# A change to a kernel

A Trainium2 kernel in raw Bass. Each change is traced through the code before it is run; then its result is given, and at the end why.

## The inputs

From the reference program:

~~~python
kernel_name = 'mk_decoder_postln_d4_seqx_r8_9e5bbc'
~~~

The reference program's inputs, by name, type and shape:

~~~text
x: float32 [4, 256, 256]
ctx_2048: float32 [4, 256, 256]
itok_BxS_13_99985: int32 [4, 256]
L0_attn_norm_scale: float32 [256]
L0_attn_split_scale: float32 [256]
L0_attn_Wq: float32 [256, 256]
L0_attn_Wk: float32 [128, 256]
L0_attn_Wv: float32 [128, 256]
L0_attn_Wo: float32 [256, 256]
L0_xattn_W_fc: float32 [256, 256]
L0_xattn_b_fc: float32 [256]
L0_xattn_W_q: float32 [256, 256]
L0_xattn_b_q: float32 [256]
L0_xattn_W_k: float32 [256, 256]
L0_xattn_b_k: float32 [256]
L0_xattn_W_v: float32 [256, 256, 1, 1]
L0_xattn_b_v: float32 [256]
L0_ffn_SU_ug: float32 [256]
L0_ffn_SU_dp: float32 [1024]
L0_ffn_Wscale_ug: float32 [2048]
L0_ffn_Wscale_dp: float32 [256]
L0_ffn_W_up: float32 [1024, 256]
L0_ffn_W_gate: float32 [1024, 256]
L0_ffn_W_down: float32 [256, 1024]
L1_attn_Wq: float32 [256, 256]
L1_attn_Wk: float32 [256, 256]
L1_attn_Wv: float32 [256, 256]
L1_attn_Wo: float32 [256, 256]
L1_xattn_Wh: float32 [2, 128, 128]
L1_xattn_wg_w: float32 [256, 256]
L1_xattn_wo_w: float32 [256, 256]
L1_xattn_gn_gamma: float32 [256]
L1_xattn_gn_beta: float32 [256]
L1_ffn_w1: float32 [1024, 256]
L1_ffn_b1: float32 [1024]
L1_ffn_w2: float32 [256, 1024]
L1_ffn_b2: float32 [256]
L2_attn_norm_w: float32 [256]
L2_attn_W_skip: float32 [256, 512]
L2_attn_W_in: float32 [256, 512]
L2_attn_conv_w: float32 [4, 1, 512]
L2_attn_conv_b: float32 [512]
L2_attn_W_delta_1: float32 [512, 128]
L2_attn_W_delta_2: float32 [128, 512]
L2_attn_b_delta_2: float32 [512]
L2_attn_W_B: float32 [512, 16]
L2_attn_W_C: float32 [512, 16]
L2_attn_A_log: float32 [512, 16]
L2_attn_W_D: float32 [512]
L2_attn_W_out: float32 [512, 256]
L2_xattn_Wq: float32 [256, 256]
L2_xattn_bq: float32 [256]
L2_xattn_Wkv: float32 [256, 512]
L2_xattn_bkv: float32 [512]
L2_xattn_Wp: float32 [256, 256]
L2_xattn_bp: float32 [256]
L2_ffn_gate_w: float32 [8, 256]
L2_ffn_w_up: float32 [704, 256]
L2_ffn_w_gate: float32 [704, 256]
L2_ffn_w_down: float32 [256, 704]
L2_ffn_up_A: float32 [8, 16, 256]
L2_ffn_up_B: float32 [8, 704, 16]
L2_ffn_gate_A: float32 [8, 16, 256]
L2_ffn_gate_B: float32 [8, 704, 16]
L2_ffn_down_A: float32 [8, 16, 704]
L2_ffn_down_B: float32 [8, 256, 16]
L3_attn_W_qkv: float32 [256, 768]
L3_attn_b_qkv: float32 [768]
L3_attn_W_out: float32 [256, 256]
L3_attn_b_out: float32 [256]
L3_ffn_gate_weight: float32 [64, 256]
L3_ffn_w_gate: float32 [64, 256, 96]
L3_ffn_w_up: float32 [64, 256, 96]
L3_ffn_w_down: float32 [64, 96, 256]
~~~

## The kernel

This version passes the check below. Parts that the changes do not touch are left out, as marked.

~~~python
from contextlib import ExitStack
import math
import numpy as np
import concourse.bass as bass
from concourse import mybir
from concourse.alu_op_type import AluOpType as ALU
ACT = mybir.ActivationFunctionType
F32 = mybir.dt.float32
BF16 = mybir.dt.bfloat16
I32 = mybir.dt.int32
AX = mybir.AxisListType
P = 128
B, S, D = 4, 256, 256
T = B * S
TILES = T // P
DC = D // P
HALF = 512
HALVES = T // HALF
NEG_BIG = -1.0e30
ROUND = 1.5 * 2.0 ** 23
LOG_255 = math.log(255.0)
# ... lines 22 to 38 left out
    heads = 2
# ... lines 40 to 123 left out
        self.nc, self.ctx = nc, ctx
# ... lines 125 to 127 left out
    def sem(self, name):
        if name not in self.sems:
            self.sems[name] = self.ctx.enter_context(self.nc.semaphore(name))
            self.base[name] = 0
        return self.sems[name]
# ... lines 133 to 142 left out
    def sb(self, ctx, name, shape, dt=F32):
        return ctx.enter_context(self.nc.sbuf_tensor(name, shape, dt))
def attention_rings(k, ctx, label, turned=3):
# ... lines 146 to 155 left out
        def _(pe):
            for g in range(n):
                if before is not None:
                    before[0](pe, g)
                if g >= 8:
                    if by_scalar(g - 8):
                        pe.wait_ge(by_act, a0 + acts(g - 8) + 1)
                    else:
                        pe.wait_ge(by_dve, d0 + g - 8 - acts(g - 8) + 1)
                for out, lhsT, rhs, start, stop, turn in products(g, k.bank(g % 8)):
                    last = nc.tensor.matmul(out, lhsT, rhs, start=start, stop=stop, is_transpose=turn,
                                            skip_group_check=True)
                last.then_inc(filled, 1)
        @block.scalar
        def _(act):
            if before is not None:
                before[1](act)
            for g in filter(by_scalar, range(n)):
                act.wait_ge(filled, f0 + g + 1)
                evacuate(g, k.bank(g % 8), nc.scalar, True).then_inc(by_act, 1)
            if on_act is not None:
                on_act(act)
        @block.vector
        def _(dve):
            if before is not None:
                before[2](dve)
            if on_dve is not None:
                on_dve(dve)
            for g in (g for g in range(n) if not by_scalar(g)):
                dve.wait_ge(filled, f0 + g + 1)
                evacuate(g, k.bank(g % 8), nc.vector, False).then_inc(by_dve, 1)
        if on_sync is not None:
            @block.sync
            def _(sp):
                on_sync(sp)
        if on_pool is not None:
            @block.gpsimd
            def _(pool):
                on_pool(pool)
# ... lines 195 to 201 left out
def scaled(nc, on_act, out, in_, scale, bias=None):
    if on_act:
        return nc.scalar.activation(out, in_, ACT.Identity, bias=0.0 if bias is None else bias, scale=scale)
# ... lines 205 to 209 left out
        return nc.scalar.activation(out, in_, ACT.Identity, bias=bias)
# ... lines 211 to 213 left out
        return nc.scalar.activation(out, in_, ACT.Relu, bias=bias)
# ... lines 215 to 227 left out
def turned(k, src):
# ... lines 229 to 236 left out
def layernorm_in(k, label, products, extras=(), times=1.0, out_scale=None, rows=None, eps=1e-5, turned_out=None):
# ... lines 238 to 250 left out
    with nc.Block(label) as block:
# ... lines 252 to 271 left out
        def _(dve):
            for i in range(TILES + 2):
# ... lines 274 to 277 left out
                if i < TILES:
# ... lines 279 to 286 left out
                    if out_scale is not None:
                        add = nc.vector.scalar_tensor_tensor(r, bank, out_scale(i), src, ALU.mult, ALU.add)
                    elif residual:
                        add = nc.vector.scalar_tensor_tensor(r, src, times, bank, ALU.mult, ALU.add)
                    else:
                        add = nc.vector.tensor_copy(r, bank)
# ... lines 293 to 327 left out
        def _(act):
            for i in range(TILES):
                act.wait_ge(rows_turned, t0 + i + 1)
                turned_out(i, k.bank(4 + i % 4)).then_inc(turned_taken, 1)
        if store is not None:
            @block.sync
            def _(sp):
                for i in range(TILES):
                    sp.wait_ge(norm_done, n0 + i + 1)
                    sp.dma_start(store[i], rows[:, i, :]).then_inc(k.sem("stored"), 16)
                sp.wait_ge(k.sem("stored"), 16 * TILES)
# ... lines 339 to 341 left out
def attention(k, label, units, per_row, scores, values, ends, n_act=3, n_of=4, row_banks=1,
# ... lines 343 to 346 left out
    s_ready, mx_ready, exp_done, turned_, by_act, by_dve, added, row_done, row_copied, row_turned = (
        k.sem(s) for s in names)
    s0, m0, e0, t0, pa0, pd0, v0, r0, rc0, rt0 = (k.at(s) for s in names)
    mx, probs, probsT = k.mx, k.probs, k.probsT
# ... lines 351 to 358 left out
    with nc.Block(label) as block:
# ... lines 360 to 407 left out
        def _(dve):
            def end_row(row):
# ... lines 410 to 413 left out
                ends(dve, row, row_bank(row)).then_inc(row_done, 1)
            for i in range(units + 3):
# ... lines 416 to 422 left out
                if 2 <= i < units + 2 and not on_act(i - 2):
                    u = i - 2
                    dve.wait_ge(turned_, t0 + u + 1)
                    if u >= 3:
                        dve.wait_ge(added, v0 + u - 2)
                    nc.vector.tensor_copy(*turned_probs(u)).then_inc(by_dve, 1)
                if i >= 3 and (i - 2) % per_row == 0:
                    row = (i - 3) // per_row
                    dve.wait_ge(added, v0 + (row + 1) * per_row)
# ... lines 432 to 442 left out
        def _(act):
            for i in range(units + 2):
                if i < units:
                    act.wait_ge(mx_ready, m0 + i + 1)
                    if i >= 4:
                        act.wait_ge(turned_, t0 + i - 3)
# ... lines 449 to 453 left out
                if i >= 2 and on_act(i - 2):
                    u = i - 2
                    act.wait_ge(turned_, t0 + u + 1)
                    if u >= 3:
                        act.wait_ge(added, v0 + u - 2)
                    nc.scalar.activation(*turned_probs(u), ACT.Copy).then_inc(by_act, 1)
# ... lines 460 to 466 left out
    row, pair = divmod(u, pairs)
    b, qt = divmod(row, S // P)
    return b, qt, pair
def head_sums_divided(k, heads, hd, out, first=0, slot=None):
# ... lines 471 to 486 left out
        def _(act):
            for i in range(TILES // 2):
                last = nc.scalar.activation(dst[:, i, :], src[:, i, :], ACT.Square, accum_out=k.ssq[:, i:i + 1])
            last.then_inc(k.sem("half_squared"), 1)
            act.wait_ge(k.sem("factors_ready"), k.at("factors_ready") + 1)
            for i in range(TILES // 2):
                nc.scalar.activation(dst[:, i, :], src[:, i, :], ACT.Copy, scale=k.inv[:, i:i + 1])
        @block.vector
        def _(dve):
            for i in range(TILES // 2, TILES):
                last = nc.vector.tensor_tensor_reduce(
                    out=dst[:, i, :], in0=src[:, i, :], in1=src[:, i, :], scale=1.0, scalar=0.0,
                    op0=ALU.mult, op1=ALU.add, accum_out=k.ssq[:, i:i + 1])
            k.link(dve, "dve_step", last)
            dve.wait_ge(k.sem("half_squared"), k.at("half_squared") + 1)
            finish(dve)
            nc.vector.engine_nop().then_inc(k.sem("factors_ready"), 1)
            for i in range(TILES // 2, TILES):
                nc.vector.tensor_scalar(dst[:, i, :], src[:, i, :], k.inv[:, i:i + 1], None, ALU.mult)
        @block.gpsimd
        def _(pool):
            pool.wait_ge(k.sem("power_base"), k.at("power_base") + 1)
            nc.gpsimd.tensor_tensor(k.powered[:, :], k.inv[:, :], k.powers[:, :], ALU.pow)\
                .then_inc(k.sem("power_done"), 1)
# ... lines 511 to 517 left out
def l0_attn(k, w):
    nc, heads, hd = k.nc, 4, 64
    wq, wk, wv, wo = (w(n, DC) for n in ("wq", "wk", "wv", "wo"))
    norm, split = w("norm"), w("split")
    with ExitStack() as ctx:
# ... lines 523 to 530 left out
        scale = k.sb(ctx, "l0_scale", [P, DC])
# ... lines 532 to 534 left out
            k.link(dve, "dve_step", nc.vector.tensor_tensor(scale[:, :], norm, split, ALU.mult))
            power(k, dve, nc.vector.tensor_scalar(k.inv[:, :], k.ssq[:, :], 1.0 / D, None, ALU.mult))
            k.link(dve, "dve_step", nc.vector.tensor_scalar(k.inv[:, :], k.powered[:, :], 1e-8, None, ALU.add))
# ... lines 538 to 557 left out
        def scores(u):
# ... lines 559 to 572 left out
        def _(dve):
            steps(dve)
def swiglu(k, label, n, products, out, gate_scale=lambda g: 1.0, up_scale=lambda g: 1.0, first=None, mask=None,
# ... lines 576 to 580 left out
    with nc.Block(label) as block:
        @block.tensor
        def _(pe):
            for g in range(n):
                if g >= 4:
                    pe.wait_ge(gated_ready, d0 + g - 3)
                for out_, lhsT, rhs, start, stop in products(g, k.bank(2 * (g % 4)), k.bank(2 * (g % 4) + 1)):
                    last = nc.tensor.matmul(out_, lhsT, rhs, start=start, stop=stop, skip_group_check=True)
                last.then_inc(ready, 1)
        @block.scalar
        def _(act):
            for g in range(n):
                act.wait_ge(ready, g0 + g + 1)
                if g >= 4:
                    act.wait_ge(gated_ready, d0 + g - 3)
                nc.scalar.activation(k.gated[:, g % 4, :], k.bank(2 * (g % 4)), ACT.Silu,
                                     scale=gate_scale(g)).then_inc(silu_ready, 1)
        @block.vector
        def _(dve):
            if first is not None:
                first(dve)
            for g in range(n):
                dve.wait_ge(silu_ready, s0 + g + 1)
                nc.vector.scalar_tensor_tensor(out(g), k.bank(2 * (g % 4) + 1), up_scale(g), k.gated[:, g % 4, :],
                                               ALU.mult, ALU.mult).then_inc(gated_ready, 1)
                if mask is not None:
                    dve.wait_ge(gated_ready, d0 + g + 1)
                    nc.vector.tensor_tensor(out(g), out(g), mask(g), ALU.mult)
        if on_sync is not None:
            @block.sync
            def _(sp):
                on_sync(sp)
# ... lines 613 to 619 left out
        last = scaled(k.nc, on_act, out[:, parity, c, cols], bank, k.half_heads[:, parity:parity + 1],
                      bias[:, parity, c:c + 1])
    return last
def attention16(k, label, q, kk, v1, out, mask=None):
    nc, hd, heads = k.nc, 16, 16
    quads, per_row, pairs = 4 * TILES, 4, 8 * TILES
    turn_back, mx, probs, probsT = k.XT, k.mx, k.probs, k.probsT
    names = ("scores_ready", "max_ready", "exp_done", "probs_turned", "probsT_by_act", "probsT_by_dve",
             "values_added", "row_done", "row_copied", "row_turned")
    s_ready, mx_ready, exp_done, turned_, by_act, by_dve, added, row_done, row_copied, row_turned = (
        k.sem(s) for s in names)
# ... lines 631 to 648 left out
    with nc.Block(f"{label}_attention") as block:
        @block.tensor
        def _(pe):
# ... lines 652 to 669 left out
            def turn(p):
# ... lines 671 to 678 left out
                last.then_inc(turned_, 1)
            def add_values(i):
# ... lines 681 to 683 left out
                if four == 0 and row >= 2:
                    pe.wait_ge(row_done, r0 + row - 1)
# ... lines 686 to 692 left out
                last.then_inc(added, 1)
# ... lines 694 to 713 left out
        def _(dve):
            def end_row(row):
                dve.wait_ge(row_turned, rt0 + row + 1)
                if row:
                    dve.wait_ge(row_done, r0 + row)
                ends(dve, row, row_bank(row)).then_inc(row_done, 1)
            for p in range(pairs + 6):
# ... lines 721 to 726 left out
                if 2 <= p < pairs + 2 and not on_act(p - 2):
                    dve.wait_ge(turned_, t0 + p - 1)
                    if p >= 6:
                        dve.wait_ge(added, v0 + (p - 2) // 2 - 1)
                    nc.vector.tensor_copy(*turned_probs(p - 2)).then_inc(by_dve, 1)
                if p >= 13 and p % 8 == 5:
                    row = p // 8 - 1
                    dve.wait_ge(added, v0 + (row + 1) * per_row)
# ... lines 735 to 741 left out
        def _(act):
            for p in range(pairs + 2):
                if p < pairs:
                    act.wait_ge(mx_ready, m0 + p + 1)
                    if p >= 4:
                        act.wait_ge(turned_, t0 + p - 3)
# ... lines 748 to 752 left out
                if p >= 2 and on_act(p - 2):
                    act.wait_ge(turned_, t0 + p - 1)
                    if p >= 6:
                        act.wait_ge(added, v0 + (p - 2) // 2 - 1)
                    nc.scalar.activation(*turned_probs(p - 2), ACT.Copy).then_inc(by_act, 1)
# ... lines 758 to 760 left out
def l0_xattn(k, w):
    nc, heads, hd = k.nc, 16, 16
# ... lines 763 to 853 left out
def l1_attn(k, w):
    nc = k.nc
    wqk, wv, wo = w("wqk", DC), w("wv", DC), w("wo", DC)
    with ExitStack() as ctx:
# ... lines 858 to 878 left out
        def scores(b):
# ... lines 880 to 892 left out
def l1_xattn(k, w):
    nc, heads = k.nc, 2
# ... lines 895 to 897 left out
    with ExitStack() as ctx:
# ... lines 899 to 920 left out
        def scores(g, bank):
# ... lines 922 to 930 left out
            k.link(dve, "dve_step", nc.vector.tensor_tensor(flat, flat, m, ALU.mult))
            k.link(dve, "dve_step", nc.vector.scalar_tensor_tensor(flat, flat, -1.0, flat, ALU.mult, ALU.max))
# ... lines 933 to 938 left out
        def with_gamma(i, bank):
            for c in range(DC):
                last = nc.scalar.activation(yT[:, c, i * P:(i + 1) * P], bank[:, c * P:(c + 1) * P], ACT.Identity,
                                            scale=gamma[:, c:c + 1], bias=beta[:, c:c + 1])
# ... lines 943 to 949 left out
def quantise_rows(k, label, src, width, weights_mean, qrows, alpha):
    nc = k.nc
    s = k.qstat
    squared, added, taken = (k.sem(n) for n in ("rows_squared", "rows_scaled", "rows_rounded"))
# ... lines 954 to 957 left out
    with nc.Block(label) as block:
        @block.scalar
        def _(act):
            for i in range(TILES):
                ins = nc.scalar.activation(k.squares[:, :width], src[:, i, :], ACT.Square, accum_out=k.ssq[:, i:i + 1])
                if i + 1 < TILES:
                    k.link(act, "act_step", ins)
            ins.then_inc(squared, 1)
            for i in filter(by_act, range(TILES)):
                act.wait_ge(added, d0 + i + 1)
                nc.scalar.activation(qrows[:, i, :], k.wide[:, i % 2, :width], ACT.Copy, bias=-ROUND).then_inc(taken, 1)
        @block.vector
        def _(dve):
# ... lines 971 to 976 left out
            k.link(dve, "dve_step", nc.vector.tensor_scalar(s[:, 1, :], k.powered[:, :], width ** -0.5, None, ALU.mult))
            k.link(dve, "dve_step", nc.vector.tensor_tensor(s[:, 2, :], s[:, 0, :], s[:, 1, :], ALU.mult))
            k.link(dve, "dve_step", nc.vector.tensor_scalar(s[:, 2, :], s[:, 2, :], 1e-5, None, ALU.max))
            k.link(dve, "dve_step", nc.vector.reciprocal(s[:, 3, :], s[:, 2, :]))
            k.link(dve, "dve_step", nc.vector.tensor_scalar(s[:, 3, :], s[:, 3, :], 127.0, None, ALU.mult))
            k.link(dve, "dve_step", nc.vector.tensor_tensor(s[:, 3, :], s[:, 3, :], s[:, 1, :], ALU.mult))
            k.link(dve, "dve_step", nc.vector.tensor_scalar(alpha[:, :], s[:, 2, :], weights_mean, 1.0 / 127,
                                                            ALU.mult, ALU.mult))
            for i in range(TILES):
# ... lines 986 to 990 left out
                nc.vector.tensor_scalar(k.wide[:, i % 2, :width], src[:, i, :], s[:, 3, i:i + 1], ROUND,
                                        ALU.mult, ALU.add).then_inc(added, 1)
                if not by_act(i):
                    dve.wait_ge(added, d0 + i + 1)
# ... lines 995 to 997 left out
        def _(pool):
            pool.wait_ge(k.sem("power_base"), k.at("power_base") + 1)
            nc.gpsimd.tensor_tensor(k.powered[:, :], k.inv[:, :], k.powers[:, :], ALU.pow)\
                .then_inc(k.sem("power_done"), 1)
# ... lines 1002 to 1007 left out
def l1_ffn(k, w):
# ... lines 1009 to 1011 left out
    with ExitStack() as ctx:
        sign1 = k.sb(ctx, "l1f_sign1", [P, DC, inter], BF16)
        sign2 = k.sb(ctx, "l1f_sign2", [P, chunks, D], BF16)
        means, sums = k.sb(ctx, "l1f_means", [P, 2]), k.sb(ctx, "l1f_sums", [P, 2])
# ... lines 1016 to 1023 left out
            def _(act):
                nc.scalar.activation(sign1[:, :, :], w1, ACT.Sign)
                nc.scalar.activation(sign2[:, :, :], w2, ACT.Sign)
            @block.vector
            def _(dve):
                for n, wn in enumerate((w1, w2)):
                    nc.vector.tensor_reduce(sums[:, n:n + 1], wn, AX.XY, ALU.add, apply_absolute_value=True)
# ... lines 1031 to 1043 left out
        def first(g, bank):
# ... lines 1045 to 1061 left out
def l3_attn(k, w):
    nc, heads, hd = k.nc, 16, 16
# ... lines 1064 to 1094 left out
def l3_xattn(k, w):
    nc, experts, per_expert = k.nc, 4, 12500 // 4
    with ExitStack() as ctx:
# ... lines 1098 to 1110 left out
                k.link(dve, "dve_step", nc.vector.tensor_tensor(own[:, e, :], own[:, e, :], own[:, e + 1, :],
                                                                ALU.subtract))
# ... lines 1113 to 1115 left out
        units = experts * DC * HALVES
        with nc.Block("l3x_up") as block:
            @block.tensor
            def _(pe):
                for g in range(units):
                    e, rest = divmod(g, 4)
                    m, cols = half_of(rest)
                    if g >= 8:
                        pe.wait_ge(gated_ready, g - 7)
                    for c in range(DC):
                        last = nc.tensor.matmul(k.bank(g % 8), k.ctxT[:, c, e * S + m * P:e * S + (m + 1) * P],
                                                k.XT[:, c, cols], start=c == 0, stop=c == DC - 1,
                                                skip_group_check=True)
                    last.then_inc(filled, 1)
            @block.scalar
            def _(act):
                for g in range(units):
                    act.wait_ge(filled, g + 1)
                    if g >= 4:
                        act.wait_ge(gated_ready, g - 3)
                    nc.scalar.activation(k.gated[:, g % 4, :], k.bank(g % 8), ACT.Silu).then_inc(silu_ready, 1)
            @block.vector
            def _(dve):
                choose(dve)
                for g in range(units):
                    e, rest = divmod(g, 4)
                    m, cols = half_of(rest)
                    dve.wait_ge(silu_ready, g + 1)
                    nc.vector.tensor_tensor(h[:, e, m, cols], k.bank(g % 8), k.gated[:, g % 4, :],
                                            ALU.mult).then_inc(gated_ready, 1)
            @block.gpsimd
            def _(pool):
                pool.wait_ge(k.sem("l3x_chosen"), 1)
                for g in range(units):
                    e, rest = divmod(g, 4)
                    m, cols = half_of(rest)
                    pool.wait_ge(gated_ready, g + 1)
                    nc.gpsimd.tensor_tensor(h[:, e, m, cols], h[:, e, m, cols], own[:, e, cols],
                                            ALU.mult).then_inc(masked, 1)
            @block.sync
            def _(sp):
                sp.dma_start(ids[:, :], k.token_ids).then_inc(ids_loaded, 16)
# ... lines 1158 to 1162 left out
def l2_attn(k, w):
# ... lines 1164 to 1167 left out
    with ExitStack() as ctx:
# ... lines 1169 to 1187 left out
            k.link(dve, "dve_step", nc.vector.tensor_copy(k.inv[:, :], k.powered[:, :]))
# ... lines 1189 to 1200 left out
                k.link(dve, "dve_step", nc.vector.tensor_scalar(out, xpad[:, c, :, 0:S], conv[:, c, 0:1], None,
                                                                ALU.mult))
# ... lines 1203 to 1226 left out
            k.link(dve, "dve_step", nc.vector.tensor_copy(bc3[:, :], bc[:, :]))
            k.link(dve, "dve_step", nc.vector.tensor_tensor(bc[:, :], bc[:, :], bc3[:, :], ALU.subtract))
            nc.vector.tensor_copy(bc3[32:64, :], bc[32:64, :])
            k.link(dve, "dve_step", nc.vector.tensor_copy(bc3[64:96, :], bc[64:96, :]))
            k.link(dve, "dve_step", nc.vector.tensor_tensor(bc[64:96, :], bc[64:96, :], bc3[64:96, :], ALU.subtract))
# ... lines 1232 to 1240 left out
        with nc.Block("l2_softplus") as block:
            @block.scalar
            def _(act):
                nc.scalar.activation(a_neg[:, :, :], alog, ACT.Exp)
                k.link(act, act_step, nc.scalar.activation(tmp, tmp, ACT.Exp, scale=-1.0))
                for c in range(chunks):
                    nc.scalar.activation(tmp[:, c, :], tmp[:, c, :], ACT.Ln, bias=1.0).then_inc(log_ready, 1)
                nc.scalar.activation(a_neg[:, :, :], a_neg[:, :, :], ACT.Copy, scale=-1.0)
            @block.vector
            def _(dve):
                for c in range(chunks):
                    dve.wait_ge(log_ready, c + 1)
                    k.link(dve, "dve_step", nc.vector.scalar_tensor_tensor(delta[:, c, :], delta[:, c, :], 0.0,
                                                                           tmp[:, c, :], ALU.max, ALU.add))
                    nc.vector.tensor_tensor(dx[:, c, :], delta[:, c, :], x[:, c, :], ALU.mult)
# ... lines 1256 to 1263 left out
        with nc.Block("l2_scan") as block:
            @block.tensor
            def _(pe):
                def sums(i, e):
# ... lines 1268 to 1293 left out
                for i in range(len(steps)):
# ... lines 1295 to 1298 left out
                    sums(i, 0)
                    if i + 1 < len(steps):
                        spread_c(i + 1)
                    sums(i, 1)
            @block.gpsimd
            def _(pool):
                for i, (pair, n) in enumerate(steps):
                    pool.wait_ge(b_copied, i + 1)
                    if i:
                        pool.wait_ge(decay_used, 2 * i)
                    if i >= 2:
                        pool.wait_ge(summed, 2 * i - 2)
                    nc.gpsimd.tensor_tensor(drive[:, (2 * i + 1) % 4, :], dx[:, 2 * pair + 1, :],
                                            b_copy[:, i % 2, :], ALU.mult).then_inc(driven, 1)
            @block.scalar
            def _(act):
                def copy_b(i):
# ... lines 1316 to 1318 left out
                    nc.scalar.activation(b_copy[:, i % 2, :], k.psum[:, 0:2, :].rearrange("p b t -> p (b t)"),
                                         ACT.Copy).then_inc(b_copied, 1)
                copy_b(0)
                for i, (pair, n) in enumerate(steps):
                    for e in range(2):
# ... lines 1324 to 1326 left out
                        nc.scalar.activation(by_batch(decay[:, e, :])[:, :, 1:], by_batch(delta[:, c, :])[:, :, 1:],
                                             ACT.Exp, scale=a_neg[:, c, n:n + 1]).then_inc(decay_ready, 1)
# ... lines 1329 to 1331 left out
            def _(dve):
# ... lines 1333 to 1342 left out
                for i, (pair, n) in enumerate(steps):
                    for e in range(2):
# ... lines 1345 to 1351 left out
                        nc.vector.tensor_tensor_scan(state[:, e, :], decay[:, e, :], drive[:, (2 * i + e) % 4, :], 0.0,
                                                     ALU.mult, ALU.add).then_inc(decay_used, 1)
# ... lines 1354 to 1360 left out
                    if n == states - 1:
                        for e in range(2):
                            c = 2 * pair + e
                            dve.wait_ge(summed, 2 * i + e + 1)
                            k.link(dve, "dve_step", nc.vector.scalar_tensor_tensor(
                                yT[:, c, :], x[:, c, :], dskip[:, c:c + 1], spread(4 + 2 * e), ALU.mult, ALU.add))
# ... lines 1367 to 1369 left out
def fake_quantised(k, dve, x, groups, size, m, inv, t):
    nc = k.nc
    k.link(dve, "dve_step", nc.vector.tensor_reduce(m, x, AX.X, ALU.max, apply_absolute_value=True))
    k.link(dve, "dve_step", nc.vector.tensor_scalar(m, m, 1.0 / 127, 1e-8, ALU.mult, ALU.max))
    k.link(dve, "dve_step", nc.vector.reciprocal(inv, m))
    k.link(dve, "dve_step", nc.vector.tensor_tensor(x, x, inv.unsqueeze(2).broadcast_to([P, groups, size]), ALU.mult))
    k.link(dve, "dve_step", nc.vector.tensor_scalar(x, x, ROUND, -ROUND, ALU.add, ALU.add))
def l2_xattn(k, w):
    nc, heads, hd, slot = k.nc, 16, 16, 64
    groups = TILES * heads
    wq, wk, wv, wp = (w(n, DC) for n in ("wq", "wk", "wv", "wp"))
    bq, bk, bv, bp = (w(n) for n in ("bq", "bk", "bv", "bp"))
    with ExitStack() as ctx:
        q, kk = k.sb(ctx, "l2x_q", [P, TILES, D]), k.sb(ctx, "l2x_k", [P, TILES, D])
        vT = k.sb(ctx, "l2x_vT", [P, DC, T])
        q_s, k_s, inv = (k.sb(ctx, f"l2x_{n}", [P, groups]) for n in ("q_s", "k_s", "inv"))
        v_s, v_inv = k.sb(ctx, "l2x_v_s", [P, DC]), k.sb(ctx, "l2x_v_inv", [P, DC])
        q_stack = k.sb(ctx, "l2x_q_stack", [P, TILES, heads, slot], BF16)
# ... lines 1388 to 1397 stand in the diff
            if g < 16:
                return rows_out(wq if g < 8 else wk, k.XT if g < 8 else k.ctxT, D)(g % 8, bank)
            return features_out(wv, k.ctxT)(g - 16, bank)
        def qkv_out(g, bank, eng, on_act):
            if g < 16:
                return copy(nc, on_act, (q if g < 8 else kk)[:, g % 8, :], bank[:, :D])
            c, cols = half_of(g - 16)
            return plus(nc, on_act, vT[:, c, cols], bank, bv[:, c:c + 1])
        emptied = (k.sem("banks_emptied_by_act"), k.sem("banks_emptied_by_dve"))
        empty0 = (k.at("banks_emptied_by_act"), k.at("banks_emptied_by_dve"))
        def biases(pool):
            nc.gpsimd.memset(q_stack[:, :, :, :], 0.0)
            nc.gpsimd.memset(k_stack, 0.0)
            for g in range(2 * TILES):
                pool.wait_ge(emptied[g % 2], empty0[g % 2] + g // 2 + 1)
                rows = (q if g < TILES else kk)[:, g % TILES, :]
                nc.gpsimd.tensor_tensor(rows, rows, bq if g < TILES else bk, ALU.add)
        project(k, "l2x_qkv", 20, qkv, qkv_out, on_pool=biases)
        by_group = lambda t: t[:, :, :].rearrange("p i (h d) -> p (i h) d", d=hd)
        part = lambda stack, n: stack[:, :, :, n * hd:(n + 1) * hd].rearrange("p i h d -> p (i h) d")
        rounded_q = k.sem("l2x_rounded_q")
        with nc.Block("l2x_round_q") as block:
            @block.vector
            def _(dve):
                k.link(dve, "dve_step", nc.vector.tensor_scalar(q[:, :, :], q[:, :, :], hd ** -0.5, None, ALU.mult))
                fake_quantised(k, dve, by_group(q), groups, hd, q_s[:, :], inv[:, :], None)
                nc.vector.engine_nop().then_inc(rounded_q, 1)
                nc.vector.tensor_copy(part(q_stack[:, :, :, :], 0), by_group(q))
                nc.vector.tensor_copy(part(q_stack[:, :, :, :], 1), by_group(q))
            @block.scalar
            def _(act):
                act.wait_ge(rounded_q, 1)
                nc.scalar.activation(part(q_stack[:, :, :, :], 2), by_group(q), ACT.Copy)
        def turn_stack(g, bank, stack):
            half_bank = bank.bitcast(BF16)
            return [(half_bank[:, i * P:(i + 1) * P], stack[:, i, 2 * g:2 * g + 2, :]
                     .rearrange("p h s -> p (h s)"), k.identity_bf[:, :], True, True, True) for i in range(TILES)]
        def round_kv(dve):
            x = by_group(kk)
            fake_quantised(k, dve, x, groups, hd, k_s[:, :], inv[:, :], None)
            k.link(dve, "dve_step", nc.vector.tensor_tensor(
                x, x, k_s[:, :].unsqueeze(2).broadcast_to([P, groups, hd]), ALU.mult))
            for n in range(3):
                k.link(dve, "dve_step", nc.vector.tensor_copy(part(k_stack, n), x))
                if n < 2:
                    k.link(dve, "dve_step", nc.vector.tensor_tensor(x, x, part(k_stack, n), ALU.subtract))
            fake_quantised(k, dve, vT[:, :, :], DC, T, v_s[:, :], v_inv[:, :], None)
            nc.vector.tensor_copy(vTi[:, :, :], vT[:, :, :])
        project(k, "l2x_turn_q", heads // 2, lambda g, bank: turn_stack(g, bank, q_stack),
                lambda g, bank, eng, on_act: copy(nc, on_act, qT[:, g, :], bank.bitcast(BF16)), on_dve=round_kv)
        def turn_kv(g, bank):
            if g < heads // 2:
                return turn_stack(g, bank, k_stack)
            half_bank, half = bank.bitcast(BF16), g - heads // 2
            return [(half_bank[:, (2 * i + c) * P:(2 * i + c + 1) * P],
                     vTi[:, c, (4 * half + i) * P:(4 * half + i + 1) * P], k.identity_bf[:, :], True, True, True)
                    for i in range(4) for c in range(DC)]
        def turn_kv_out(g, bank, eng, on_act):
            if g < heads // 2:
                return copy(nc, on_act, kT[:, g, :], bank.bitcast(BF16))
# ... lines 1458 to 1468 stand in the diff
                for i in range(units + lag):
                    if i < units:
                        tile, h = divmod(i, heads)
                        rows = slice(h % 2 * slot, h % 2 * slot + 3 * hd)
                        if i >= 3:
                            pe.wait_ge(exp, i - 2)
                        for half in range(HALVES):
                            last = nc.tensor.matmul(score_banks(i)[:, half, :], qT[rows, h // 2, tile * P:(tile + 1) * P],
# ... lines 1477 to 1541 stand in the diff
        layernorm_in(k, "l2x_out", rows_out(wp, oT, D), extras=(lambda i: bp,))
def l2_ffn(k, w):
    nc, experts, rank, hidden = k.nc, 8, 16, 704
    chunks = -(-hidden // P)
    rows_of = [min(P, hidden - m * P) for m in range(chunks)]
    gate_w, wu, wg = w("gate", DC), w("wu", DC), w("wg", DC)
    wd, ua, ga, da = w("wd", chunks), w("ua", DC), w("ga", DC), w("da", chunks)
    ub, gb, db, iota = (w(n) for n in ("ub", "gb", "db", "iota"))
    U32 = mybir.dt.uint32
    with ExitStack() as ctx:
        logits, top = k.sb(ctx, "l2f_logits", [P, TILES, experts]), k.sb(ctx, "l2f_top", [P, TILES, 8])
        index, index_f = k.sb(ctx, "l2f_index", [P, TILES, 8], U32), k.sb(ctx, "l2f_index_f", [P, TILES, 8])
        chosen = k.sb(ctx, "l2f_chosen", [P, 2, 2, B])
        by_seq = k.sb(ctx, "l2f_by_seq", [8, S])
        mx, total = k.sb(ctx, "l2f_mx", [8, 1]), k.sb(ctx, "l2f_total", [8, 1])
# ... lines 1557 to 1567 left out
        project(k, "l2f_logits", TILES, rows_out(gate_w, k.XT, experts),
                lambda g, bank, eng, on_act: copy(nc, on_act, logits[:, g, :], bank[:, :experts]))
# ... lines 1570 to 1579 left out
        units = HALVES * chunks
# ... lines 1581 to 1583 left out
        with nc.Block("l2f_experts") as block:
            @block.tensor
            def _(pe):
                def low_products(g):
                    n, half = divmod(g, HALVES)
# ... lines 1589 to 1626 left out
                for r in range(2):
                    for i in range(TILES):
                        last = nc.tensor.matmul(k.bank(2 * r + i // 4)[:, i % 4 * P:(i % 4 + 1) * P],
                                                pick[:, r, i, :],
                                                k.identity_bf[:, :], start=True, stop=True, skip_group_check=True)
# ... lines 1632 to 1671 left out
            def _(dve):
# ... lines 1673 to 1681 left out
                k.link(dve, "dve_step", nc.vector.tensor_copy(index_f[:, :, :], index[:, :, :]))
# ... lines 1683 to 1691 left out
                nc.vector.tensor_reduce(mx[:, :], k.bank(6)[:8, :S], AX.X, ALU.max, negate=True).then_inc(seq_max, 1)
# ... lines 1693 to 1706 left out
                def mask_down(half):
# ... lines 1708 to 1710 left out
                    k.link(dve, "dve_step", nc.vector.scalar_tensor_tensor(
                        down[:, cols], k.bank(7), 2.0, mask[:, 1, cols], ALU.mult, ALU.mult))
                    nc.vector.tensor_tensor(down[:, cols], down[:, cols], part[:, :], ALU.add).then_inc(down_masked, 1)
                for i in range(units + 1):
# ... lines 1715 to 1721 left out
                    if i >= 1:
# ... lines 1723 to 1730 left out
                        nc.vector.tensor_tensor(t_up[:rows, ring, :], k.bank(second_pair(u))[:rows, :],
                                                base[:rows, ring, 0, :], ALU.add).then_inc(up_added, 1)
                        dve.wait_ge(gate_copied, u + 1)
                        nc.vector.tensor_tensor(t_gate[:rows, ring, :], k.bank(second_pair(u) + 1)[:rows, :],
                                                base[:rows, ring, 1, :], ALU.add).then_inc(gate_added, 1)
# ... lines 1736 to 1755 left out
            def _(pool):
                for u in range(units):
                    m, rows, ring = u % chunks, rows_of[u % chunks], u % 2
                    pool.wait_ge(first_weighed, u + 1)
                    pool.wait_ge(second_weighed, u + 1)
                    nc.gpsimd.tensor_tensor(mixed[:rows, m, half_cols(u)], ch[:rows, 0, ring, :],
                                            ch[:rows, 1, ring, :], ALU.add).then_inc(mixed_added, 1)
            @block.scalar
            def _(act):
                for g in range(4):
                    act.wait_ge(low_filled, g + 1)
                    nc.scalar.activation(low[:, g // 2, g % 2 * HALF:(g % 2 + 1) * HALF], k.bank(g),
                                         ACT.Copy).then_inc(low_copied, 1)
                act.wait_ge(base_filled, 1)
                nc.scalar.activation(base[:, 0, 0, :], k.bank(first_pair(0)), ACT.Copy).then_inc(up_copied, 1)
                act.wait_ge(seq_max, 1)
                nc.scalar.activation(by_seq[:, :], k.bank(6)[:8, :S], ACT.Exp, bias=mx[:, :],
                                     accum_out=total[:, :]).then_inc(seq_exp, 1)
                act.wait_ge(masks_filled, 1)
                for n in range(4):
                    nc.scalar.activation(mask[:, n // 2, n % 2 * HALF:(n % 2 + 1) * HALF], k.bank(n),
                                         ACT.Copy).then_inc(masks_copied, 1)
                act.wait_ge(shares_filled, 1)
                for n in range(4):
                    nc.scalar.activation(share[:, n // 2, n % 2 * HALF:(n % 2 + 1) * HALF], k.bank(n),
                                         ACT.Copy).then_inc(shares_copied, 1)
                for i in range(1, units + 1):
                    if i < units:
# ... lines 1784 to 1787 left out
                        nc.scalar.activation(base[:rows, i % 2, 0, :], k.bank(first_pair(i))[:rows, :],
                                             ACT.Copy).then_inc(up_copied, 1)
# ... lines 1790 to 1806 left out
def l3_ffn(k, w):
# ... lines 1808 to 1810 left out
    with ExitStack() as ctx:
        p, kept = k.sb(ctx, "l3f_p", [P, TILES, experts]), k.sb(ctx, "l3f_kept", [P, TILES, experts])
        top = k.sb(ctx, "l3f_top", [P, TILES, 8])
        mx, total = k.sb(ctx, "l3f_mx", [P, TILES]), k.sb(ctx, "l3f_total", [P, TILES])
# ... lines 1815 to 1824 left out
        def load_weights(sp, j, slot):
            sp.dma_start(wgu[:, slot, :, :].rearrange("p c f -> p (c f)"), k.expert_gu[j]).then_inc(loaded[slot], 16)
            sp.dma_start(wd[:, slot, :], k.expert_down[j]).then_inc(loaded[slot], 16)
# ... lines 1828 to 1834 left out
        with nc.Block("l3f_route") as block:
            @block.vector
            def _(dve):
                nc.vector.memset(zeros[:, :], 0.0)
                k.link(dve, "dve_step", nc.vector.tensor_reduce(mx[:, :], p[:, :, :], AX.X, ALU.max))
                nc.vector.tensor_tensor(p[:, :, :], p[:, :, :], spread(mx[:, :]), ALU.subtract).then_inc(max_ready, 1)
                dve.wait_ge(exp_ready, 1)
                k.link(dve, "dve_step", nc.vector.tensor_reduce(total[:, :], p[:, :, :], AX.X, ALU.add))
                k.link(dve, "dve_step", nc.vector.reciprocal(total[:, :], total[:, :]))
                k.link(dve, "dve_step", nc.vector.tensor_tensor(p[:, :, :], p[:, :, :], spread(total[:, :]), ALU.mult))
# ... lines 1845 to 1850 left out
                k.link(dve, "dve_step", nc.vector.tensor_scalar(kept[:, :, :], kept[:, :, :], 0.0, None, ALU.is_lt))
                k.link(dve, "dve_step", nc.vector.tensor_tensor(p[:, :, :], p[:, :, :], kept[:, :, :], ALU.mult))
                k.link(dve, "dve_step", nc.vector.tensor_reduce(total[:, :], p[:, :, :], AX.X, ALU.add))
# ... lines 1854 to 1856 left out
            def _(act):
                act.wait_ge(max_ready, 1)
                nc.scalar.activation(p[:, :, :], p[:, :, :], ACT.Exp).then_inc(exp_ready, 1)
# ... lines 1860 to 1865 left out
        with nc.Block("l3f_experts") as block:
            @block.sync
            def _(sp):
                sp.dma_start(k.c_scratch, cT[:, :]).then_inc(stored, 16)
# ... lines 1870 to 1875 left out
                sp.wait_ge(stored, 16)
                for slot in range(slots - 1):
                    load_rows(0, slot)
                sp.wait_ge(down_done, 2)
                load_weights(sp, slots - 1, slots - 1)
                load_rows(0, slots - 1)
                with sp.Fori(1, tiles // slots) as i:
                    for slot in range(slots):
                        sp.wait_ge(down_done, slots * i + slot - slots + 3)
# ... lines 1885 to 1916 left out
            def _(act):
                with act.Fori(0, tiles // slots) as i:
                    for n in range(2 * slots):
                        act.wait_ge(gate_up, 2 * slots * i + n + 1)
                        act.wait_ge(h_ready, 2 * slots * i + n + 1)
                        nc.scalar.activation(silu[:, n % 2, :], k.bank(2 * (n % 2)),
                                             ACT.Silu).then_inc(silu_ready, 1)
# ... lines 1924 to 1948 left out
def decoder(nc, layouts, x, ctxT, consts, tokens, packs, expert_gu, expert_down, out):
    with ExitStack() as ctx:
# ... lines 1951 to 1953 left out
        sb = lambda name, shape, dt=F32: k.sb(ctx, name, shape, dt)
        k.psum = ctx.enter_context(nc.psum_tensor("psum", [P, 8, HALF], F32))
        k.bank = lambda i: k.psum[:, i, :]
# ... lines 1957 to 1963 left out
        k.mx, k.recip = sb("mx", [P, 4, 2]), sb("recip", [P, 16])
        k.token_ids = tokens
        k.identity_bf, k.ones = sb("identity_bf", [P, P], BF16), sb("ones", [P, P])
# ... lines 1967 to 1970 left out
        def load(eng, n):
# ... lines 1972 to 1976 left out
            eng.dma_start(arena[n % 2][:, :width], packs[stage]).then_inc(loaded[n % 2], 16)
        first, later = k.sem("inputs_loaded"), k.sem("context_loaded")
        with nc.Block("start") as block:
            @block.sync
            def _(sp):
                sp.dma_start(k.X[:, :, :], x).then_inc(first, 16)
                sp.dma_start(k.consts[:, :], consts).then_inc(first, 16)
                load(sp, 0)
                sp.dma_start(k.ctxT[:, :, :], ctxT).then_inc(later, 16)
                sp.wait_ge(first, 32)
            @block.vector
            def _(dve):
                nc.vector.memset(k.minus_half[:, :], -0.5)
                nc.vector.memset(k.ones[:, :], 1.0)
                dve.wait_ge(first, 32)
                nc.vector.tensor_copy(k.identity_bf[:, :], k.identity[:, :])
        for n, stage in enumerate(STAGES):
            with nc.Block(f"weights{stage}") as block:
                @block.sync
                def _(sp):
                    if n + 1 < len(STAGES):
                        load(sp, n + 1)
                    if stage in packs:
                        sp.wait_ge(loaded[n % 2], 16 * loads[n % 2])
                    if n == 1:
                        sp.wait_ge(later, 16)
# ... lines 2003 to 2035 left out
~~~

## The check

Each version is built for the chip and then run in the instruction-level simulator with its race detector on. The run must end, and the outputs must be finite and agree with the reference within bounds. A version can fail by a data race, a semaphore race, a deadlock, NaN or inf, wrong values, a read of memory that it has not written, or a refusal by the build. The simulator fills memory that was never written with NaN and refuses most reads of bytes that still belong to an earlier tile.

## Change 1, to the kernel above

~~~diff
--- before.py
+++ after.py
@@ -1388,10 +1388,11 @@
         qT, kT = (k.sb(ctx, f"l2x_{n}T", [P, heads // 2, T], BF16) for n in "qk")
         vTi, v = k.sb(ctx, "l2x_vTi", [P, DC, T], BF16), k.sb(ctx, "l2x_v", [P, TILES, D], BF16)
         mx, sums = k.sb(ctx, "l2x_mx", [P, 4, 2]), k.sb(ctx, "l2x_sums", [P, 2, heads])
-        rings = k.sb(ctx, "l2x_rings", [P, 13 * T // 2])
+        rings = k.sb(ctx, "l2x_rings", [P, 5 * T])
         e = rings[:, :3 * T].rearrange("p (n t) -> p n t", n=3)
-        whole = rings[:, 3 * T:9 * T // 2].bitcast(BF16).rearrange("p (n t) -> p n t", n=3)
-        pT = rings[:, 9 * T // 2:13 * T // 2].bitcast(BF16).rearrange("p (n c t) -> p n c t", n=4, c=TILES)
+        whole = rings[:, 3 * T:5 * T].bitcast(BF16).rearrange("p (n t) -> p n t", n=4)
+        pT = q_stack[:, :, :, :].rearrange("p i h s -> p (i h s)")[:, :6 * T].rearrange("p (m n c t) -> p m n c t",
+                                                                                       m=2, n=3, c=TILES)
         k_stack = rings[:, :TILES * heads * slot // 2].bitcast(BF16).rearrange("p (i h s) -> p i h s", i=TILES, h=heads)
         o, oT = q, vT
         def qkv(g, bank):
@@ -1458,11 +1459,17 @@
             half = g - heads // 2
             return copy(nc, on_act, v[:, 4 * half:4 * half + 4, :].rearrange("p i d -> p (i d)"), bank.bitcast(BF16))
         project(k, "l2x_turn_kv", heads // 2 + 2, turn_kv, turn_kv_out)
-        units, lag = TILES * heads, 5
-        names = ("scores", "max_taken", "bias_ready", "exp", "rounded", "added", "row")
-        scores, max_taken, bias_ready, exp, rounded, added, row_done = (k.sem("l2x_" + n) for n in names)
-        turned_into = [k.sem(f"l2x_turned_into{slot_}") for slot_ in range(4)]
+        units, lag = TILES * heads, 6
+        names = ("scores", "max_taken", "bias_ready", "exp", "rounded", "turned", "turned_copied", "added", "row")
+        scores, max_taken, bias_ready, exp, rounded, turned_, turned_copied, added, row_done = (
+            k.sem("l2x_" + n) for n in names)
+        turned_into = [k.sem(f"l2x_turned_into{n}") for n in range(3)]
         score_banks = lambda u: k.psum[:, 2 * (u % 3):2 * (u % 3) + 2, :]
+        by_dma = lambda u: u % 2 == 1
+        pT_of = lambda u: pT[:, u % 2, u // 2 % 3, :, :]
+        out_of = lambda tile, first, n: k.bank(7)[:, tile % 2 * D + first:tile % 2 * D + first + n]
+        def wait_for_landed(eng, u):
+            eng.wait_ge(turned_into[u // 2 % 3], 16 * (u // 6 + 1))
         with nc.Block("l2x_attention") as block:
             @block.tensor
             def _(pe):
@@ -1477,65 +1484,88 @@
                                                     kT[rows, h // 2, half * HALF:(half + 1) * HALF],
                                                     start=True, stop=True)
                         last.then_inc(scores, 1)
+                    if 3 <= i < units + 3 and not by_dma(i - 3):
+                        u = i - 3
+                        pe.wait_ge(rounded, u + 1)
+                        if u >= 2:
+                            pe.wait_ge(turned_copied, u // 2)
+                        for c in range(TILES):
+                            last = nc.tensor.transpose(k.bank(6).bitcast(BF16)[:, c * P:(c + 1) * P],
+                                                       whole[:, u % 4, c * P:(c + 1) * P], k.identity_bf[:, :])
+                        last.then_inc(turned_, 1)
                     if i >= lag:
                         u = i - lag
                         tile, h = divmod(u, heads)
-                        pe.wait_ge(turned_into[u % 4], 16 * (u // 4 + 1))
+                        if by_dma(u):
+                            wait_for_landed(pe, u)
+                        else:
+                            pe.wait_ge(turned_copied, u // 2 + 1)
                         if h == 0 and tile >= 2:
                             pe.wait_ge(row_done, tile - 1)
                         for c in range(TILES):
-                            last = nc.tensor.matmul(k.bank(6 + tile % 2)[:, h * hd:(h + 1) * hd], pT[:, u % 4, c, :],
+                            last = nc.tensor.matmul(out_of(tile, h * hd, hd), pT_of(u)[:, c, :],
                                                     v[:, c, h * hd:(h + 1) * hd], start=c == 0, stop=c == TILES - 1)
                         last.then_inc(added, 1)
             @block.vector
             def _(dve):
-                for i in range(units + lag):
+                for i in range(units + lag + 1):
                     if i < units:
                         dve.wait_ge(scores, i + 1)
+                        if i >= 4:
+                            dve.wait_ge(exp, i - 3)
                         nc.vector.tensor_reduce(mx[:, i % 4, 0:1], score_banks(i), AX.XY, ALU.max,
                                                 negate=True).then_inc(max_taken, 1)
-                        if i >= 4:
-                            dve.wait_ge(exp, i - 3)
+                    if 2 <= i < units + 2:
+                        u = i - 2
+                        dve.wait_ge(exp, u + 1)
+                        if u >= 4:
+                            if by_dma(u):
+                                wait_for_landed(dve, u - 4)
+                            else:
+                                dve.wait_ge(turned_, u // 2 - 1)
+                        nc.vector.tensor_scalar(whole[:, u % 4, :], e[:, u % 3, :], ROUND, -ROUND,
+                                                ALU.add, ALU.add).then_inc(rounded, 1)
+                    if i < units:
                         dve.wait_ge(max_taken, i + 1)
                         nc.vector.tensor_scalar(mx[:, i % 4, 1:2], mx[:, i % 4, 0:1], q_s[:, i:i + 1], LOG_255,
                                                 ALU.mult, ALU.add).then_inc(bias_ready, 1)
-                    if i >= lag and (i - lag + 1) % heads == 0:
-                        tile = (i - lag) // heads
+                    if i > lag and (i - lag) % heads == 0:
+                        tile = (i - lag) // heads - 1
                         dve.wait_ge(added, heads * (tile + 1))
                         if tile:
                             dve.wait_ge(row_done, tile)
                         k.link(dve, "dve_step", nc.vector.reciprocal(k.recip[:, :], sums[:, tile % 2, :]))
                         nc.vector.tensor_tensor(
                             o[:, tile, :].rearrange("p (h d) -> p h d", h=heads),
-                            k.bank(6 + tile % 2)[:, :D].rearrange("p (h d) -> p h d", h=heads),
+                            out_of(tile, 0, D).rearrange("p (h d) -> p h d", h=heads),
                             k.recip[:, :].unsqueeze(2).broadcast_to([P, heads, hd]), ALU.mult).then_inc(row_done, 1)
             @block.scalar
             def _(act):
-                for i in range(units):
-                    tile, h = divmod(i, heads)
-                    act.wait_ge(bias_ready, i + 1)
-                    if i >= 3:
-                        act.wait_ge(rounded, i - 2)
-                    if h == 0 and tile >= 2:
-                        act.wait_ge(row_done, tile - 1)
-                    nc.scalar.activation(e[:, i % 3, :], score_banks(i).rearrange("p b t -> p (b t)"),
-                                         ACT.Exp, bias=mx[:, i % 4, 1:2], scale=q_s[:, i:i + 1],
-                                         accum_out=sums[:, tile % 2, h:h + 1]).then_inc(exp, 1)
-            @block.gpsimd
-            def _(pool):
-                for i in range(units):
-                    pool.wait_ge(exp, i + 1)
-                    if i >= 3:
-                        pool.wait_ge(turned_into[(i - 3) % 4], 16 * ((i - 3) // 4 + 1))
-                    nc.gpsimd.tensor_scalar(whole[:, i % 3, :], e[:, i % 3, :], ROUND, -ROUND,
-                                            ALU.add, ALU.add).then_inc(rounded, 1)
+                for i in range(units + 4):
+                    if i < units:
+                        tile, h = divmod(i, heads)
+                        act.wait_ge(bias_ready, i + 1)
+                        if i >= 3:
+                            act.wait_ge(rounded, i - 2)
+                        if h == 0 and tile >= 2:
+                            act.wait_ge(row_done, tile - 1)
+                        nc.scalar.activation(e[:, i % 3, :], score_banks(i).rearrange("p b t -> p (b t)"),
+                                             ACT.Exp, bias=mx[:, i % 4, 1:2], scale=q_s[:, i:i + 1],
+                                             accum_out=sums[:, tile % 2, h:h + 1]).then_inc(exp, 1)
+                    if i >= 3 and i - 3 < units and not by_dma(i - 3):
+                        u = i - 3
+                        act.wait_ge(turned_, u // 2 + 1)
+                        if u >= 6:
+                            act.wait_ge(added, u - 5)
+                        nc.scalar.activation(pT_of(u), k.bank(6).bitcast(BF16)
+                                             .rearrange("p (c t) -> p c t", c=TILES), ACT.Copy).then_inc(turned_copied, 1)
             @block.sync
             def _(sp):
-                for i in range(units):
-                    sp.wait_ge(rounded, i + 1)
-                    if i >= 4:
-                        sp.wait_ge(added, i - 3)
-                    sp.dma_start(pT[:, i % 4, :, :], whole[:, i % 3, :], transpose=True).then_inc(turned_into[i % 4], 16)
+                for u in range(1, units, 2):
+                    sp.wait_ge(rounded, u + 1)
+                    if u >= 6:
+                        sp.wait_ge(added, u - 5)
+                    sp.dma_start(pT_of(u), whole[:, u % 4, :], transpose=True).then_inc(turned_into[u // 2 % 3], 16)
         project(k, "l2x_o_turned", DC * HALVES, turned(k, o),
                 lambda g, bank, eng, on_act: scaled(nc, on_act, oT[:, g // 2, half_of(g)[1]], bank,
                                                     v_s[:, g // 2:g // 2 + 1]))
~~~

### Trace

1. The hunks in order.
   - Buffers: `rings` shrinks from 6656 to 5120 fp32 columns. `whole` becomes four bf16 slots at 3T:5T. `pT` moves onto `q_stack` as [2, 3, 8, 128] slots.
   - Setup: `lag` goes 5 to 6. Semaphores `turned` and `turned_copied` are added, and `turned_into` drops from 4 to 3. `out_of` places both row slots in bank 7.
   - PE: even units are transposed into bank 6, and the value products go to `out_of`.
   - DVE: it takes over the rounding, waits on `exp` before the maximum, and ends a row two trips later.
   - ACT: it copies bank 6 into `pT_of(u)` for even units.
   - Pool: its block is removed. SP: it transposes odd units only.

2. Shapes. `e` is 0:3072 and `whole` is 3072:5120 fp32, which is 4096 bf16 or four slots of 1024. `k_stack` needs 8·16·64/2 = 4096 columns and fits in 5120. `q_stack` has 8192 bf16 per partition, and `[:6 * T]` takes 6144 = 2·3·8·128. Space shrinks by 6 KiB per partition.

3. Does `pT` overwrite live data in `q_stack`? Its last reader is `turn_stack(g, bank, q_stack)` in the `l2x_turn_q` project, and the `l2x_turn_kv` project comes between that and attention. `k_stack` is last read in `turn_kv`, also before the attention block. Each `pT` slot is written by an ACT copy or a DMA before PE reads it. Nothing live is lost.

4. The `pT` ring. Units u and u+6 share a slot: u=0, 2, 4 take m=0 slots 0, 1, 2, and u=6 returns to slot 0. ACT at u=6 waits `added` ≥ 1, so unit 0 has been read. SP at u=7 waits `added` ≥ 2, so unit 1 has been read. At u=126 ACT waits 121, which is unit 120. These match.

5. The DMA semaphores. Units 1, 3, 5 use indices 0, 1, 2, each waited at 16. Unit 7 uses index 0 at 16·(7//6+1) = 32. Can units 1 and 7 be in flight together? `sp.wait_ge(added, u - 5)` holds unit 7 until unit 1 is added, and PE had waited for 16 before that. DVE also waits on 16 for unit 1 before rounding unit 5, ahead of rounding unit 7. No two increments mix. All transposing DMAs come from SP, so there is one transpose stream.

6. The `whole` ring. Rounding u=4 waits `turned_` ≥ 1, which is unit 0's transpose. Rounding u=6 waits 2, which is unit 2. Rounding u=5 waits until unit 1 has landed. For u=126 the wait is 62, and unit 122 is the 62nd even unit. The removed Pool waits on `exp` and the landed transfer reappear on DVE as `dve.wait_ge(exp, u + 1)` and these waits.

7. `e`, `mx` and `sums`. ACT at i=3 waits `rounded` ≥ 1 before refilling e slot 0. DVE at i=4 waits `exp` ≥ 1 before writing mx slot 0, and that exp itself followed `bias_ready`, so both mx columns are finished with. `sums` for tile 2 waits `row_done` ≥ 1. Each is ordered by a completion.

8. Bank 6. The transposes for u=2 wait `turned_copied` ≥ 1, the copy of unit 0. ACT for u=2 waits `turned_` ≥ 2. Eight bf16 blocks of 128 fill 2048 bytes, exactly one bank. A bf16 transpose output matches its input dtype, each innermost run is even and aligned, and ACT may read bf16 from PSUM. Writer and reader alternate.

9. Can the new order deadlock? At trip i PE turns i−3, which needs `rounded` i−2 from DVE trip i−1, and that trip needs scores through unit i−1, already issued by PE. PE adds i−6, copied by ACT at its trip i−3. ACT's copy of u at trip u+3 follows exp of u+3, whose bias comes from DVE trip u+3. DVE trip u+3 needs nothing later than the PE transpose of u−3 or a landed unit in that range. The last trips run to PE i=133, DVE i=134 and ACT i=131: unit 126 is copied at ACT i=129, and the last row ends at DVE i=134 with `added` ≥ 128. The PE loop issues unit 127 at i=133. No cycle.

10. Bank 7. Formerly the rows lay in `k.bank(6 + tile % 2)`, two different banks. Now `out_of` gives tile 0 columns 0:256 and tile 1 columns 256:512 of the same bank. Is DVE's read of one half ordered with PE's writes to the other?
    - DVE at i=22: (22−6)%16 = 0, tile 0. It waits `added` ≥ 16, then reads `out_of(0, 0, D)` in the `tensor_tensor`.
    - PE at i=22: u=16, tile 1, h=0. It waits `turned_copied` ≥ 9. The wait `if h == 0 and tile >= 2` does not apply. It writes bank 7 columns 256:272 on all partitions.
    - Unit 16's copy needs its own rounding (DVE trip 18) and `added` ≥ 11. Neither includes the row read at DVE trip 22.
    - Later units have the same gap. Unit 17 is rounded at DVE trip 19 and its DMA needs `added` ≥ 12.

11. Does a later tile close it? For tile 2, u=32, PE waits `row_done` ≥ 1, which covers the reuse of columns 0:256 after tile 0. The read of tile 1 yields `row_done` 2, which u=32 does not wait for, so tile 1's read again stands against tile 2's writes in one bank. Bytes are disjoint, so values need no further wait. By the Trainium skill's PSUM page, though, a TensorE write and a VectorE read in one bank and quadrant collide even at disjoint columns, with an error and corrupted reads, so the guard must go by bank. The old two-bank layout kept this pair apart; the new one has no such line.

12. Accumulation in bank 7. Every head's eight products are issued consecutively, start to stop, so a later `start` clears bits only of finished groups. That gives no wrong sum.

13. Other operands. DVE rounding from fp32 SBUF to bf16 is legal and repeats the two-add form of `fake_quantised`. The SP transpose is 2-byte, from SBUF into SBUF. `reciprocal` to `k.recip` is followed by `k.link`, and its reuse waits `row_done`.

14. Weighing. The slot rings, semaphore counts and tails hold. The one fault found is DVE's row-end read of bank 7 against PE's products for the next tile, first at unit 16 and unordered at each of the first seven row ends. Whether the detector judges PSUM by bank or by bytes is not visible in the printed lines; by bytes the version would be clean. The forecast is a PSUM bank conflict, reported as a data race in `l2x_attention`.

Verdict before the run: it fails with a data race (chance of passing: 42 in 100).

### Result

The version failed with a data race.

~~~text
PsumBankConflict: PSUM bank conflict (core 0): DVE READ(psum) and the earlier PE WRITE(psum) both use PSUM bank 7, partitions 0-31, and nothing orders them: the earlier instruction is PE instruction #2425 and engine DVE is only synchronized with PE instructions through #2395.
Prior Instruction I-7956 :  PE Matmult out=[dt.float32@psum_set+3872:[[4096, 128], [1, 16]]] in=[dt.bfloat16@l2x_v_set+288:[[2048, 128], [1, 16]], dt.bfloat16@l2x_q_stack_set+128:[[8192, 128], [1, 128]]] start_tensor_calc=False stop_tensor_calc=False tile_size=(128, 128) tile_position=(0, 0) 
Current Instruction I-9964 : DVE TensorTensor wait:S[dve_step]>=98 out=[dt.float32@l2x_q_set:[[2048, 128], [1, 256]]] in=[dt.float32@psum_set+3584:[[4096, 128], [1, 256]], dt.float32@recip_set:[[16, 128], [1, 16], [0, 16]]] op=AluOpType.mult  update:S[l2x_row]++1
~~~

## Trying a fix

Step 10 found this. DVE's read at psum +3584 is tile 0's half; PE's write at +3872 is 7·512 + 288, the second product of unit 18 (tile 1, h=2). PE must wait for the previous row's `row_done` before a row's first product.

~~~diff
--- before.py
+++ after.py
@@ -1501,6 +1501,6 @@
                         else:
                             pe.wait_ge(turned_copied, u // 2 + 1)
-                        if h == 0 and tile >= 2:
-                            pe.wait_ge(row_done, tile - 1)
+                        if h == 0 and tile >= 1:
+                            pe.wait_ge(row_done, tile)
                         for c in range(TILES):
                             last = nc.tensor.matmul(out_of(tile, h * hd, hd), pT_of(u)[:, c, :],
~~~

PE's first product of tile t now follows the DVE read of tile t−1, and `added` already puts that read after the row's products. The new risk is deadlock. At PE trip 22 the scores of unit 22 and the transpose of unit 18 are already issued, and DVE's row end at trip 22 needs only `added` 16, from PE trip 21. The last such wait, at trip 118, fits likewise. A later hidden fault remains possible. Chance of passing: 88 in 100.

The patched version passed the check.

The run confirms the wait at tiles 1 to 7 (it was not run on a chip). It cures the fault: PE no longer writes one half of bank 7 during the row end's read of the other, and that overlap is given up. Against "needs only `added` 16", DVE's trip 22 first waits `scores` ≥ 23 and `exp` ≥ 21, and the failing read waited on `dve_step`. PE's part is issued before its new wait.

## Why change 1 failed

The deciding rule, in the message and the Trainium skill's PSUM page, is that guards go by bank and quadrant. Before the change `k.bank(6 + tile % 2)` kept adjacent tiles in different banks, so `row_done, tile - 1` was enough. On a chip, overlap of the two raises `PSUM_COLLISION` and can corrupt the read even at disjoint columns (not run).

The trace in hindsight. The forecast was right, and steps 10 and 11 decided it. One sentence of step 9 is false: DVE trip u+3 does need something later than the PE transpose of u−3, for example `scores` ≥ u+4 from PE trip u+3. PE issues those scores before it needs the copy of unit u, so the conclusion that there is no cycle stands, and the patched version ran to the end with one more PE wait. The trace named unit 16 as the first unordered product; the message names unit 18, in the same unguarded stretch, because PE may run on to it before DVE's read. "Later units have the same gap" in step 10 is too wide: within tile 1 it holds for units 17 and 18 only. Before unit 19 PE waits at trip 25 for `rounded` ≥ 23, which comes from DVE trip 24, after the row end's read at trip 22. The open doubt in step 14, whether the detector judges PSUM by bank or by bytes, is settled: it reports bank 7 although the columns are disjoint. The trace named no second fault, and the patched version showed none.

To carry over. When a change puts two PSUM slots into the same bank and quadrant, check that each engine's accesses to either slot are ordered with every other engine's accesses to the other slot. A wait that covers only reuse of the same columns is not enough.
